# A change to a kernel

A Trainium2 kernel in Tile for eight cores. Each change is traced through the code before it is run; then its result is given, and at the end why.

## The reference

~~~python
import numpy as np
import jax
import jax.numpy as jnp
def _softmax(x, axis=-1):
    return jax.nn.softmax(x, axis=axis)
def _gelu(x):
    return jax.nn.gelu(x, approximate=True)
def _silu(x):
    return jax.nn.silu(x)
def _sigmoid(x):
    return jax.nn.sigmoid(x)
def _layernorm(x, axis=-1, eps=1e-5):
    m = jnp.mean(x, axis=axis, keepdims=True)
    v = jnp.var(x, axis=axis, keepdims=True)
    return (x - m) / jnp.sqrt(v + eps)
def _scatter_add(tgt, idx, src, axis=0):
    return tgt.at[idx].add(src)
def _segment_sum(src, seg, n):
    return jax.ops.segment_sum(src, seg, n)
kernel_name = 'mk_adj_preln_d2_adj_512_ff51d0'
def setup_float32(seed: int = 0):
    np.random.seed(seed)
    _w = jnp.asarray
    def _rec_inputs():
        import jax
        import jax.numpy as jnp
        _gk = jax.random.key(0)
        x = -0.000125 + 0.9999 * jax.random.normal(jax.random.fold_in(_gk, 1), (16, 1024, 512), jnp.float32)
        _a = jax.random.bernoulli(jax.random.fold_in(_gk, 2), 0.03125, (1024, 1024))
        _af = _a.astype(jnp.float32)
        adj = _af
        return x, adj
    x, adj = _rec_inputs()
    def _L0_gnn_setup():
        import jax, jax.numpy as jnp
        import numpy as np
        ALPHA = 0.2
        key = jax.random.key(0)
        k0, k1, k2, k3 = jax.random.split(key, 4)
        B, N, C, F = (64, 1024, 512, 512)
        x = jax.random.normal(k0, (B, N, C), dtype=jnp.float32)
        W = jax.random.normal(k1, (C, F), dtype=jnp.float32) * (1.414 / np.sqrt(C + F))
        a = jax.random.normal(k2, (2 * F, 1), dtype=jnp.float32) * (1.414 / np.sqrt(2 * F + 1))
        beta = jnp.ones((1,), dtype=jnp.float32)
        mask = (jax.random.uniform(k3, (N, N)) < 0.3).astype(jnp.float32)
        return {'x': x, 'W': W, 'a': a, 'beta': beta, 'mask': mask}
    _L0_gnn_all = _L0_gnn_setup()
    _L0_gnn_in = {k: v for k, v in _L0_gnn_all.items() if k in ('W', 'a', 'beta', )}
    del _L0_gnn_all
    def _L1_gnn_setup():
        import jax, jax.numpy as jnp
        import numpy as np
        B, N, D, O = (8, 4096, 512, 512)
        key = jax.random.key(0)
        k1, k2, k3, k4 = jax.random.split(key, 4)
        x = jax.random.normal(k1, (B, N, D), dtype=jnp.float32)
        adj = jax.random.uniform(k2, (N, N), dtype=jnp.float32)
        weight = jax.random.normal(k3, (D, O), dtype=jnp.float32) * 0.02
        bias = jax.random.normal(k4, (O,), dtype=jnp.float32) * 0.02
        return {'x': x, 'adj': adj, 'weight': weight, 'bias': bias}
    _L1_gnn_all = _L1_gnn_setup()
    _L1_gnn_in = {k: v for k, v in _L1_gnn_all.items() if k in ('weight', 'bias', )}
    del _L1_gnn_all
    return {
        "x": x,
        "adj": adj,
        "L0_gnn_W": _L0_gnn_in["W"],
        "L0_gnn_a": _L0_gnn_in["a"],
        "L0_gnn_beta": _L0_gnn_in["beta"],
        "L1_gnn_weight": _L1_gnn_in["weight"],
        "L1_gnn_bias": _L1_gnn_in["bias"],
    }
def reference_float32(x, adj, L0_gnn_W, L0_gnn_a, L0_gnn_beta, L1_gnn_weight, L1_gnn_bias):
    import jax
    import jax.numpy as jnp
    def _L0_gnn_ref(x, W, a, beta, mask):
        import jax, jax.numpy as jnp
        import numpy as np
        ALPHA = 0.2
        F_ = W.shape[1]
        h = jnp.einsum('bnc,cf->bnf', x, W)
        a1, a2 = (a[:F_, 0], a[F_:, 0])
        s1 = jnp.einsum('bnf,f->bn', h, a1)
        s2 = jnp.einsum('bnf,f->bn', h, a2)
        e = jax.nn.leaky_relu(s1[:, :, None] + s2[:, None, :], negative_slope=ALPHA)
        e = e * mask[None, :, :]
        att = jax.nn.softmax(e, axis=2)
        h_prime = jnp.einsum('bij,bjf->bif', att, h)
        return jax.nn.elu(h_prime + beta * h)
    def _L1_gnn_ref(x, adj, weight, bias):
        import jax, jax.numpy as jnp
        import numpy as np
        B, N, D, O = (8, 4096, 512, 512)
        y = jnp.einsum('nm,bmd->bnd', adj, x)
        out = jnp.einsum('bnd,do->bno', y, weight) + bias
        return out
    h = jnp.maximum(_layernorm(x, axis=-1), 0.0)
    x = x + _L0_gnn_ref(h, L0_gnn_W, L0_gnn_a, L0_gnn_beta, adj)
    h = jnp.maximum(_layernorm(x, axis=-1), 0.0)
    x = x + _L1_gnn_ref(h, adj, L1_gnn_weight, L1_gnn_bias)
    return x
_drawn_inputs = setup_float32
def setup_float32(seed=0):
    import zlib
    import numpy as np
    out = dict(_drawn_inputs(seed))
    spreads = {}
    factors = {'L0_gnn_a': 8.0, 'L1_gnn_bias': 8.0}
    for name, (base, spread) in spreads.items():
        noise = np.random.default_rng([zlib.crc32(name.encode()), seed]).standard_normal(out[name].shape)
        drawn = base * np.exp(spread * noise) if base else spread * noise
        out[name] = jnp.asarray(drawn.astype(out[name].dtype))
    for name, factor in factors.items():
        out[name] = (out[name] * factor).astype(out[name].dtype)
    return out
def setup_inputs():
    return {k: jnp.asarray(v).astype(jnp.bfloat16) for k, v in setup_float32(0).items()}
def reference(**inputs):
    out = reference_float32(**{k: v.astype(jnp.float32) for k, v in inputs.items()})
    return jax.tree.map(lambda v: v.astype(jnp.bfloat16), out)
~~~

## The kernel

This version passes the check below.

~~~python
import concourse.bass as bass
import concourse.tile as tile
from concourse import mybir
from concourse.libnrt import (
    PhysicalAddress,
    get_dma_mask_from_physical,
    logical_to_physical_core_id,
)
from concourse.masks import make_identity
ACT = mybir.ActivationFunctionType
ALU = mybir.AluOpType
F32 = mybir.dt.float32
BF16 = mybir.dt.bfloat16
ENG = mybir.EngineType
P = 128
NT = 8
C = 512
KC = 4
EPS = 1e-5
SLOPE = 0.2
PR = {
    "ap": ["DVE", "DVE", "DVE", "POOL", "DVE", "POOL", "DVE", "POOL"],
    "va": ([0, 1] * 4, [0, 1] * 4),
    "prep": -209,
    "tail": 196,
    "xb": (517, 501),
    "ln": -432,
    "lnd": 157,
    "s1": 211,
    "h1": 374,
    "h1d": 178,
    "adj": -1301,
    "sm1": -1045,
    "sm1d": -122,
    "att1": -420,
    "l1": (0, -106, 312, 401),
    "ev": ["DVE", "ACT", "ACT", "DVE", "DVE", "DVE", "DVE", "DVE"],
    "h0": -343,
    "lm": ([0, 1, 0, 0, 0, 0, 0, 1], [0, 1, 0, 0, 1, 1, 1, 1]),
    "ue": ([1, 0, 0, 0, 0, 0, 0, 0], [0, 0, 0, 1, 0, 0, 0, 0]),
    "he": (["ACT", "DVE", "DVE", "ACT", "ACT", "DVE", "ACT", "DVE"], ["DVE", "DVE", "ACT", "ACT", "ACT", "DVE", "ACT", "ACT"]),
}
class Token:
    def __init__(self, res):
        self.res, self.left = res, 0
class Op:
    def __init__(self, eng, dur, prio, fn, deps, acq, use, lag=0.0):
        self.lag = lag
        self.eng, self.dur, self.prio, self.fn = eng, dur, prio, fn
        self.deps = [d for d in deps if d is not None]
        self.acq, self.use = acq, use
        self.end = None
class Plan:
    LAT = 0.13
    def __init__(self, slots):
        self.free = dict(slots)
        self.ops = []
    def token(self, res):
        return Token(res)
    def add(self, eng, dur, prio, fn, deps=(), acq=(), use=(), lag=0.0):
        op = Op(eng, dur, prio, fn, deps, list(acq), list(use), lag)
        for tk in op.use:
            tk.left += 1
        self.ops.append(op)
        return op
    def order(self):
        import heapq
        users = {}
        missing = {}
        for op in self.ops:
            missing[op] = len(op.deps)
            for d in op.deps:
                users.setdefault(d, []).append(op)
        ready_at = {op: 0.0 for op in self.ops}
        engines = {op.eng: 0.0 for op in self.ops}
        waiting = {e: [] for e in engines}
        for op in self.ops:
            if missing[op] == 0:
                waiting[op.eng].append(op)
        now, events, out, seq = 0.0, [], [], 0
        pending = []
        while len(out) < len(self.ops):
            for ev in [p for p in pending if p[0] <= now + 1e-9]:
                pending.remove(ev)
                self.free[ev[1]] += 1
            for e in engines:
                if engines[e] > now + 1e-9:
                    continue
                best = None
                for op in waiting[e]:
                    if ready_at[op] > now + 1e-9 or any(self.free[t.res] <= 0 for t in op.acq):
                        continue
                    if best is None or op.prio < best.prio:
                        best = op
                if best is None:
                    continue
                waiting[e].remove(best)
                for t in best.acq:
                    self.free[t.res] -= 1
                best.start, best.end = now, now + best.dur
                engines[e] = best.end
                heapq.heappush(events, best.end)
                out.append(best)
                for t in best.use:
                    t.left -= 1
                    t.last = max(getattr(t, "last", 0.0), best.end + best.lag)
                    if t.left == 0:
                        pending.append((t.last + self.LAT, t.res))
                        heapq.heappush(events, t.last + self.LAT)
                for u in users.get(best, ()):
                    missing[u] -= 1
                    lat = best.lag + (0.07 if u.eng == e else self.LAT)
                    ready_at[u] = max(ready_at[u], best.end + lat)
                    heapq.heappush(events, best.end + lat)
                    if missing[u] == 0:
                        waiting[u.eng].append(u)
            if len(out) == len(self.ops):
                break
            nxt = None
            while events:
                t = heapq.heappop(events)
                if t > now + 1e-9:
                    nxt = t
                    break
            assert nxt is not None, "no group can start"
            now = nxt
        self.span = max(op.end for op in self.ops)
        return out
def input_shard_spec():
    return {"x": (("core_a", "core_b", "hbm"), None, None)}
def kernel(tc: tile.TileContext, ins: dict, outs: list) -> None:
    nc = tc.nc
    x, adj, w0 = ins["x"], ins["adj"], ins["L0_gnn_W"]
    avec, beta = ins["L0_gnn_a"], ins["L0_gnn_beta"]
    w1, bias = ins["L1_gnn_weight"], ins["L1_gnn_bias"]
    out = outs[0]
    groups = [list(range(8))]
    from contextlib import ExitStack
    with ExitStack() as es:
        pool = lambda name, bufs=1, **kw: es.enter_context(tc.sbuf_pool(name=name, bufs=bufs, **kw))
        const = pool("const")
        persist = pool("persist")
        arena = pool("arena")
        arena2 = pool("arena2")
        small = pool("small", 6)
        dram = es.enter_context(tc.tile_pool(name="dram", bufs=1, space=bass.MemoryType.DRAM))
        s2d = dram.tile([2 * NT, P], F32, name="s2d")
        work = pool("work", 2)
        ps = es.enter_context(tc.psum_pool(name="ps", bufs=7))
        ps_s = es.enter_context(tc.psum_pool(name="ps_s", bufs=1))
        xg = [[persist.tile([P, 2, C], BF16, name=f"x{b}_{g}") for g in range(4)] for b in range(2)]
        xt = [[xg[b][t // 2][:, t % 2, :] for t in range(NT)] for b in range(2)]
        a_sb = const.tile([P, 2, 4], BF16, name="a_sb")
        beta_b = const.tile([P, 1], BF16, name="beta_b")
        w1s = const.tile([P, KC, C], BF16, name="w1s")
        bias_b = arena.tile([P, C], BF16, name="bias_b", offset=43008)
        biasm1 = const.tile([P, C], F32, name="biasm1")
        adjT = persist.tile([P, NT, 1024], BF16, name="adjT")
        hn2 = [[persist.tile([P, C], BF16, name=f"hn2{b}_{t}") for t in range(NT)] for b in range(2)]
        hnT = [[arena.tile([P, KC, 512], BF16, name=f"hnT{b}_{g}", offset=(2 * b + g) * 4096) for g in range(2)] for b in range(2)]
        wT = arena.tile([P, KC, 4, P], BF16, name="wT", offset=16384)
        w0s = arena.tile([P, KC, C], BF16, name="w0s", offset=36864)
        adjg = [arena2.tile([P, 2, 1024], BF16, name=f"adj{g}", offset=4096 * g) for g in range(4)]
        adjs = [adjg[t // 2][:, t % 2, :] for t in range(NT)]
        h = [
            [arena.tile([P, C], BF16, name=f"h0_{t}", offset=20480 + 1024 * t) for t in range(NT)],
            [arena2.tile([P, C], BF16, name=f"h1_{t}", offset=16384 + 1024 * t) for t in range(NT)],
        ]
        s28 = [arena.tile([P, 1024], F32, name="s28_0", offset=28672), arena2.tile([P, 1024], F32, name="s28_1", offset=24576)]
        s22 = [arena.tile([P, 1024], F32, name="s22_0", offset=32768), arena2.tile([P, 1024], F32, name="s22_1", offset=28672)]
        s1 = [const.tile([P, 2, NT], F32, name=f"s1_{b}") for b in range(2)]
        ident = const.tile([P, P], BF16, name="ident")
        mv1 = [const.tile([P, NT, 2], F32, name=f"mv1_{b}") for b in range(2)]
        identb = const.tile([P, P], BF16, name="identb")
        identf = arena.tile([P, P], F32, name="identf", offset=40960)
        mhalf = const.tile([P, 8], F32, name="mhalf")
        beta_f = const.tile([P, 1], F32, name="beta_f")
        v_sb = const.tile([P, KC, 2], BF16, name="v_sb")
        v2b = arena.tile([P, KC, P], BF16, name="v2b", offset=44032)
        N_L, N_P, N_PT = 3, 3, 4
        ring = {"L": (32768, 4096, N_L), "Pm": (32768 + 4096 * N_L, 2048, N_P), "PT": (32768 + 4096 * N_L + 2048 * N_P, 2048, N_PT)}
        turns = {k: 0 for k in ring}
        def rotating(kind, shape, dt):
            base, size, n = ring[kind]
            k = turns[kind]
            turns[kind] += 1
            return arena2.tile(shape, dt, name=f"{kind}{k}", offset=base + size * (k % n))
        pl = Plan({"bk": 7, "sps": 1, "hn": 3, "L": N_L, "Pm": N_P, "PT": N_PT, "t": 2, "r": 2, "u": 2, "x1p": 5, "yT": 2, "ost": 3})
        add, token = pl.add, pl.token
        def load(at, dst, srcap, prio):
            return add("IN%d" % prio, at, 0, lambda: nc.sync.dma_start(out=dst, in_=srcap))
        loads = []
        clock = [2.0]
        def queue(dst, srcap, us):
            clock[0] += us
            loads.append((dst, srcap))
            return add("IN%d" % len(loads), clock[0], 0, None)
        ld_x = [[None] * NT, [None] * NT]
        def load_x(b, g, n):
            for k in range(n):
                srcap = x[b, (2 * g + k * 2 // n) * P : (2 * g + (k + 1) * 2 // n) * P, :].rearrange("(t p) c -> p t c", p=P)
                o = queue(xg[b][g][:, k * 2 // n : (k + 1) * 2 // n, :], srcap, 0.78 / n)
                for t in range(k * 2 // n, (k + 1) * 2 // n):
                    ld_x[b][2 * g + t] = o
        load_x(0, 0, 2)
        load_x(0, 1, 1)
        ld_w0 = queue(w0s[:], w0[:, :].rearrange("(k p) f -> p k f", p=P), 1.5)
        ld_a = queue(a_sb[:], avec[:, :].rearrange("(s p k) o -> p s (k o)", s=2, k=4), 0.05)
        load_x(0, 2, 1)
        load_x(0, 3, 1)
        ld_beta = queue(beta_b[:], beta[:].partition_broadcast(P), 0.05)
        ld_adj = []
        for g in range(4):
            o = queue(adjg[g][:], adj[2 * g * P : (2 * g + 2) * P, :].rearrange("(t p) m -> p t m", p=P), 1.55)
            ld_adj += [o, o]
        for g in range(4):
            load_x(1, g, 1)
        ld_bias = queue(bias_b[:], bias[:].partition_broadcast(P), 0.4)
        ld_w1 = queue(w1s[:], w1[:, :].rearrange("(k p) f -> p k f", p=P), 1.5)
        add("SP", clock[0] - 4.0, -2000, None)
        V = {}
        def mk_const():
            make_identity(nc, ident[:])
            nc.gpsimd.tensor_copy(identf[:], ident[:])
            nc.gpsimd.memset(mhalf[:], -0.5)
        o_const = add("POOL", 1.0, -1000, mk_const)
        o_beta = add("POOL", 0.2, -900, lambda: nc.gpsimd.tensor_copy(beta_f[:], beta_b[:]), [ld_beta])
        o_beta = add("POOL", 0.35, -900, lambda: nc.gpsimd.tensor_scalar(identb[:], ident[:], beta_f[:], 0.0, op0=ALU.mult, op1=ALU.add), [o_beta, o_const])
        o_bias = add("POOL", 1.45, 60, lambda: nc.gpsimd.tensor_scalar(biasm1[:], bias_b[:], -1.0, None, op0=ALU.add), [ld_bias])
        def prep_v():
            w0k = w0s.rearrange("p c (q k) -> p c k q", k=4)
            evs = []
            for ct in range(KC):
                tk = token("bk")
                def tr(ct=ct):
                    V["wtp", ct] = ps.tile([P, NT, P], BF16, tag="bank", name="bank")
                    for k in range(4):
                        nc.tensor.transpose(V["wtp", ct][:, k, :], w0k[:, ct, k, :], ident[:])
                o = add("PE", 0.4, -480 + ct, tr, [ld_w0, o_const], [tk], [tk])
                evs.append(add("ACT", 0.5, -480 + ct, lambda ct=ct: nc.scalar.copy(wT[:, ct], V["wtp", ct][:, 0:4, :]), [o], [], [tk]))
            tk = token("sps")
            def mmv():
                V["vps"] = ps_s.tile([P, KC, 2], F32, name="sps")
                for ct in range(KC):
                    for k in range(4):
                        nc.tensor.matmul(V["vps"][:, ct, :], lhsT=wT[:, ct, k, :], rhs=a_sb[:, :, k], start=(k == 0), stop=(k == 3))
            o = add("PE", 1.0, -470, mmv, evs + [ld_a], [tk], [tk])
            o1 = add("DVE", 0.1, -470, lambda: nc.vector.tensor_copy(v_sb[:], V["vps"][:]), [o], [], [tk])
            o2 = add("DVE", 0.4, -469, lambda: nc.vector.tensor_copy(v2b[:], v_sb[:, :, 1:2].to_broadcast([P, KC, P])), [o1])
            return o1, o2
        def stats(keys, srcs, prio, depss):
            n, key0, os_ = len(keys), keys[0], []
            for q, key in enumerate(keys):
                def f(q=q, key=key):
                    if q == 0:
                        if key0[0] == "ln1":
                            V[key0, "mvs"] = mv1[key0[1]][:, key0[2] : key0[2] + n, :]
                        else:
                            V[key0, "mvs"] = small.tile([P, n, 2], F32, name="mvs")
                    V[key, "mv"] = V[key0, "mvs"][:, q, :]
                    st = V[key, "st"] = small.tile([P, 6], F32, name="st")
                    nc.vector.bn_stats(st[:], srcs[q]())
                o = add("DVE", 0.61, prio, f, list(depss[q]) + os_[:1])
                def f2(key=key):
                    nc.vector.bn_aggr(V[key, "mv"], V[key, "st"][:])
                os_.append(add("DVE", 0.09, prio, f2, [o]))
            def f3():
                ve = V[key0, "ve"] = small.tile([P, n], F32, name="ve")
                nc.vector.tensor_scalar(ve[:], V[key0, "mvs"][:, :, 1], EPS, None, op0=ALU.add)
            o = add("DVE", 0.07, prio, f3, os_)
            def f4():
                rs = V[key0, "rss"] = small.tile([P, n], F32, name="rss")
                nc.gpsimd.tensor_tensor(rs[:], V[key0, "ve"][:], mhalf[:, 0:n], op=ALU.pow)
            o = add("POOL", 0.51, prio, f4, [o, o_const])
            def f5():
                nm = V[key0, "nms"] = small.tile([P, n], F32, name="nms")
                nc.vector.scalar_tensor_tensor(nm[:], V[key0, "mvs"][:, :, 0], -1.0, V[key0, "rss"][:], op0=ALU.mult, op1=ALU.mult)
                for q, key in enumerate(keys):
                    V[key, "rs"], V[key, "nmr"] = V[key0, "rss"][:, q : q + 1], nm[:, q : q + 1]
            return add("DVE", 0.07, prio, f5, [o])
        o_hnT = [[None] * NT, [None] * NT]
        def lh(b, t, k):
            return hnT[b][t // 4][:, k, (t % 4) * P : (t % 4 + 1) * P]
        def ln1(b, ts, prio, engs):
            keys = [("ln1", b, t) for t in ts]
            o = stats(keys, [lambda t=t: xt[b][t] for t in ts], prio, [[ld_x[b][t]] for t in ts])
            for k, t in enumerate(ts):
                ln1_tile(b, t, prio + k, engs[k], keys[k], o)
        def ln1_tile(b, t, prio, apply_eng, key, o):
            tkh = token("hn")
            def ap():
                hn = V[key, "hn"] = work.tile([P, C], BF16, name="hn", bufs=3)
                mv, rs, nm = V[key, "mv"], V[key, "rs"], V[key, "nmr"]
                if apply_eng == "ACT":
                    nc.scalar.activation(hn[:], xt[b][t], ACT.Identity, bias=nm, scale=rs)
                elif apply_eng == "POOL":
                    nc.gpsimd.tensor_scalar(hn[:], xt[b][t], rs, nm, op0=ALU.mult, op1=ALU.add)
                else:
                    nc.vector.tensor_scalar(hn[:], xt[b][t], rs, nm, op0=ALU.mult, op1=ALU.add)
            if b == 1:
                def ap():
                    hn = V[key, "hn"] = work.tile([P, C], BF16, name="hn", bufs=3)
                    nc.scalar.activation(hn[:], xt[b][t], ACT.Relu, bias=V[key, "nmr"], scale=V[key, "rs"])
                o = add("ACT", 0.72, prio, ap, [o], [tkh], [tkh])
                dst = hnT[b][t // 4][:, :, (t % 4) * P : (t % 4 + 1) * P]
                o_hnT[b][t] = add("SP", 1.16, prio, lambda: nc.sync.dma_start_transpose(out=dst, in_=V[key, "hn"][:]), [o], [], [tkh], lag=2.0)
                return
            o = add(apply_eng, {"ACT": 0.72, "POOL": 0.65, "DVE": 0.33}[apply_eng], prio, ap, [o], [tkh], [tkh])
            tk = token("bk")
            def tr():
                tp = V[key, "tp"] = ps.tile([P, NT, P], BF16, tag="bank", name="bank")
                for k in range(KC):
                    nc.tensor.transpose(tp[:, k, :], V[key, "hn"][:, k * P : (k + 1) * P], ident[:])
            o = add("PE", 0.3, prio, tr, [o, o_const], [tk], [tk, tkh])
            dst = hnT[b][t // 4][:, :, (t % 4) * P : (t % 4 + 1) * P]
            o_hnT[b][t] = add("ACT", 0.49, prio, lambda: nc.scalar.activation(dst, V[key, "tp"][:, 0:4, :], ACT.Relu), [o], [], [tk])
        def smm(b, prio, ov1, ov2):
            oo = []
            for g in range(2):
                tk = token("bk")
                def f(g=g):
                    sp = V["s2", b, g] = ps.tile([P, 512], F32, tag="bank", name="bank")
                    for k in range(KC):
                        nc.tensor.matmul(sp[:], lhsT=v2b[:, k, :], rhs=hnT[b][g][:, k, :], start=(k == 0), stop=(k == KC - 1))
                o = add("PE", 1.06, prio + g, f, o_hnT[b][4 * g : 4 * g + 4] + [ov2], [tk], [tk])
                oo.append(add("ACT", 0.5, prio + g, lambda g=g: nc.scalar.mul(s22[b][:, g * 512 : (g + 1) * 512], V["s2", b, g][:], SLOPE), [o], [], [tk]))
                oo.append(add("DVE", 0.6, prio + g, lambda g=g: nc.vector.tensor_scalar(s28[b][:, g * 512 : (g + 1) * 512], V["s2", b, g][:], 1.0 - SLOPE, None, op0=ALU.mult), [o], [], [tk]))
            oo += scol(b, prio + 2, ov1, 1)[1]
            return oo
        def scol(b, prio, ov1, n):
            tk, o = token("sps"), []
            for t in range(NT):
                def f(t=t):
                    if t == 0:
                        V["s1", b] = ps_s.tile([P, NT, 2], F32, name="sps")
                    for k in range(KC):
                        nc.tensor.matmul(V["s1", b][:, t, 0:n], lhsT=lh(b, t, k), rhs=v_sb[:, k, 0:n], start=(k == 0), stop=(k == KC - 1))
                o.append(add("PE", 0.25, prio, f, [o_hnT[b][t], ov1] + o[:1], [tk] if t == 0 else [], [tk]))
            o1 = add("DVE", 0.08, prio, lambda: nc.vector.tensor_copy(s1[b][:, 0], V["s1", b][:, :, 0]), o, [], [tk])
            o2 = add("DVE", 0.08, prio, lambda: nc.vector.tensor_scalar(s1[b][:, 1], V["s1", b][:, :, 0], SLOPE, None, op0=ALU.mult), o, [], [tk])
            if n == 1:
                return o, [o1, o2]
            def f():
                V["s2c"] = arena.tile([P, 2, NT], F32, name="s2c", offset=41984)
                nc.vector.tensor_scalar(V["s2c"][:, 0], V["s1", b][:, :, 1], 1.0 - SLOPE, None, op0=ALU.mult)
            o3 = add("DVE", 0.08, prio, f, o, [], [tk])
            o4 = add("DVE", 0.08, prio, lambda: nc.vector.tensor_scalar(V["s2c"][:, 1], V["s1", b][:, :, 1], SLOPE, None, op0=ALU.mult), [o3], [], [tk])
            return [o3, o4], [o1, o2]
        def smm_dram(b, prio, ov1):
            o, oo = scol(b, prio, ov1, 2)
            tk = token("bk")
            def f():
                V["s2t"] = ps.tile([2 * NT, P], F32, tag="bank", name="bank")
                nc.tensor.transpose(V["s2t"][:], V["s2c"].rearrange("p a t -> p (a t)"), identf[:])
            o = add("PE", 0.3, prio, f, o + [o_const], [tk], [tk])
            def f():
                V["s2r"] = arena.tile([2 * NT, P], F32, name="s2r", offset=41472)
                nc.scalar.copy(V["s2r"][:], V["s2t"][:])
            o = add("ACT", 0.2, prio, f, [o], [], [tk])
            o = add("SP", 0.38, prio, lambda: nc.sync.dma_start(out=s2d[:], in_=V["s2r"][:]), [o], lag=1.8)
            row = s2d[:, :].rearrange("(a t) p -> a (t p)", a=2)
            o_a = add("SP", 0.38, prio, lambda: nc.sync.dma_start(out=s28[b][:], in_=row[0].partition_broadcast(P)), [o], lag=3.0)
            o_b = add("SP", 0.38, prio, lambda: nc.sync.dma_start(out=s22[b][:], in_=row[1].partition_broadcast(P)), [o], lag=4.2)
            return oo + [o_a, o_b]
        o_h = [[None] * NT, [None] * NT]
        def hmm(b, t, prio, eng):
            tk = token("bk")
            def f():
                hp = V["hp", b, t] = ps.tile([P, C], F32, tag="bank", name="bank")
                for k in range(KC):
                    nc.tensor.matmul(hp[:], lhsT=lh(b, t, k), rhs=w0s[:, k, :], start=(k == 0), stop=(k == KC - 1))
            o = add("PE", 1.06, prio, f, [o_hnT[b][t], ld_w0], [tk], [tk])
            cp = nc.scalar.copy if eng == "ACT" else nc.vector.tensor_copy
            o_h[b][t] = add(eng, 0.5 if eng == "ACT" else 0.61, prio, lambda: cp(h[b][t][:], V["hp", b, t][:]), [o], [], [tk])
        def sm(b, i, prio, o_s, ev_eng):
            tkL, tkP, tkT, tkt = token("L"), token("Pm"), token("PT"), token("bk")
            if PR["lm"][b][i] == 1:
                def f():
                    L = V["L", b, i] = rotating("L", [P, 1024], F32)
                    nc.vector.tensor_scalar(L[:], s28[b][:], s1[b][:, 0, i : i + 1], s1[b][:, 1, i : i + 1], op0=ALU.add, op1=ALU.max)
                o = add("DVE", 0.72, prio + PR["prep"], f, o_s, [tkL], [tkL])
                o = add("POOL", 2.3, prio, lambda: nc.gpsimd.tensor_tensor(V["L", b, i][:], V["L", b, i][:], s22[b][:], op=ALU.add), [o])
            else:
                def f():
                    L = V["L", b, i] = rotating("L", [P, 1024], F32)
                    if PR["lm"][b][i] == 2:
                        nc.scalar.activation(L[:], s28[b][:], ACT.Identity, bias=s1[b][:, 0, i : i + 1])
                    else:
                        nc.gpsimd.tensor_scalar(L[:], s28[b][:], 1.0, s1[b][:, 0, i : i + 1], op0=ALU.mult, op1=ALU.add)
                if PR["lm"][b][i] == 2:
                    o = add("ACT", 1.05, prio + PR["prep"], f, o_s, [tkL], [tkL])
                else:
                    o = add("POOL", 1.12, prio + PR["prep"], f, o_s, [tkL], [tkL])
                def f():
                    L = V["L", b, i]
                    nc.vector.scalar_tensor_tensor(L[:], L[:], s1[b][:, 1, i : i + 1], s22[b][:], op0=ALU.max, op1=ALU.add)
                o = add("DVE", 1.2, prio, f, [o])
            def f():
                L = V["L", b, i]
                m = V["m", b, i] = small.tile([P, 1], F32, name="m")
                nc.vector.tensor_tensor_reduce(L[:], L[:], adjs[i], 1.0, -3.0e38, ALU.mult, ALU.max, m[:])
            o = add("DVE", 1.15, prio, f, [o, ld_adj[i]])
            def f():
                nm = V["nm", b, i] = small.tile([P, 1], F32, name="nm")
                nc.vector.tensor_scalar(nm[:], V["m", b, i][:], -1.0, None, op0=ALU.mult)
            o = add("DVE", 0.07, prio - 5, f, [o])
            def f():
                Pm = V["Pm", b, i] = rotating("Pm", [P, 1024], BF16)
                Z = V["Z", b, i] = small.tile([P, 1], F32, name="Z")
                nc.scalar.activation(Pm[:], V["L", b, i][:], ACT.Exp, bias=V["nm", b, i][:], accum_out=Z[:])
            o_e = add("ACT", 1.14, prio, f, [o], [tkP], [tkL, tkP])
            def f():
                blk = V["Pm", b, i][:, i * P : (i + 1) * P]
                nc.vector.scalar_tensor_tensor(blk, identb[:], V["Z", b, i][:], blk, op0=ALU.mult, op1=ALU.add)
            o_d = add("DVE", 0.27, prio - 5, f, [o_e, o_beta])
            def f():
                rz = V["rz", b, i] = small.tile([P, 1], F32, name="rz", bufs=10)
                nc.vector.reciprocal(rz[:], V["Z", b, i][:])
            o_rz = add("DVE", 0.08, prio - 4, f, [o_e])
            if ev_eng == "SP":
                def f():
                    PT = V["PT", b, i] = rotating("PT", [P, NT, P], BF16)
                    nc.sync.dma_start_transpose(out=PT[:], in_=V["Pm", b, i][:])
                return add("SP", 1.18, prio - 5, f, [o_d], [tkT], [tkP, tkT], lag=2.0), o_rz, tkT
            def f():
                tp = V["tp", b, i] = ps.tile([P, NT, P], BF16, tag="bank", name="bank")
                for j in range(NT):
                    nc.tensor.transpose(tp[:, j, :], V["Pm", b, i][:, j * P : (j + 1) * P], ident[:])
            o = add("PE", 0.55, prio - 5, f, [o_d, o_const], [tkt, tkT], [tkt, tkP])
            def f():
                PT = V["PT", b, i] = rotating("PT", [P, NT, P], BF16)
                (nc.scalar.copy if ev_eng == "ACT" else nc.vector.tensor_copy)(PT[:], V["tp", b, i][:])
            o = add(ev_eng, 0.91 if ev_eng == "ACT" else 0.61, prio - 5, f, [o], [], [tkt, tkT])
            return o, o_rz, tkT
        o_hn2 = [[None] * NT, [None] * NT]
        o_x1b = [[None] * NT, [None] * NT]
        o_att = [[None] * NT, [None] * NT]
        def att(b, i, prio, smr, pe_prio=None):
            o_pt, o_rz, tkT = smr
            tkm, tkt, tkr, tku, tkx = token("bk"), token("t"), token("r"), token("u"), token("x1p")
            def f():
                zp = V["zp", b, i] = ps.tile([P, C], F32, tag="bank", name="bank")
                for j in range(NT):
                    nc.tensor.matmul(zp[:], lhsT=V["PT", b, i][:, j, :], rhs=h[b][j][:], start=(j == 0), stop=(j == NT - 1))
            o_att[b][i] = o = add("PE", 2.12, pe_prio if pe_prio is not None else prio, f, [o_pt] + o_h[b], [tkm], [tkm, tkT])
            def f():
                t_ = V["t", b, i] = work.tile([P, C], F32, name="t_")
                nc.scalar.activation(t_[:], V["zp", b, i][:], ACT.Exp, scale=V["rz", b, i][:])
            o1 = add("ACT", 0.58, prio, f, [o, o_rz], [tkt], [tkm, tkt])
            def f():
                r_ = V["r", b, i] = work.tile([P, C], F32, name="r_")
                nc.scalar.activation(r_[:], V["zp", b, i][:], ACT.Relu, scale=V["rz", b, i][:])
            o2 = add("ACT", 0.58, prio, f, [o, o_rz], [tkr], [tkm, tkr])
            va = PR["va"][b][i] and not PR["ue"][b][i]
            if PR["ue"][b][i]:
                def f():
                    u_ = V["u", b, i] = work.tile([P, C], F32, name="u_")
                    nc.gpsimd.tensor_scalar(u_[:], V["t", b, i][:], 1.0, 0.0, op0=ALU.min, op1=ALU.max)
                o = add("POOL", 0.65, prio + PR["tail"], f, [o1], [tku], [tkt, tku])
                o = add("POOL", 1.13, prio + PR["tail"], lambda: nc.gpsimd.tensor_tensor(V["u", b, i][:], V["u", b, i][:], V["r", b, i][:], op=ALU.add), [o, o2], [], [tkr, tku])
            else:
                def f():
                    u_ = V["u", b, i] = work.tile([P, C], F32, name="u_")
                    su = None
                    if va:
                        su = V["su", b, i] = small.tile([P, 1], F32, name="su")[:]
                    nc.vector.scalar_tensor_tensor(u_[:], V["t", b, i][:], 1.0, V["r", b, i][:], op0=ALU.min, op1=ALU.add, accum_out=su)
                o = add("DVE", 0.67 if va else 0.61, prio + PR["tail"], f, [o1, o2], [tku], [tkt, tkr, tku])
            o_u = o
            def f():
                x1p = V["x1p", b, i] = work.tile([P, C], F32, name="x1p", bufs=5)
                nc.gpsimd.tensor_tensor(x1p[:], V["u", b, i][:], xt[b][i], op=ALU.add)
            o_x = add("POOL", 1.13, prio + PR["tail"], f, [o], [tkx], [tku, tkx])
            key = ("ln2", b, i)
            if va:
                pr = prio + PR["tail"]
                def f():
                    nm = V[key, "nmean"] = small.tile([P, 1], F32, name="nmean")
                    nc.vector.tensor_scalar(nm[:], V["su", b, i], -1.0 / C, mv1[b][:, i, 0:1], op0=ALU.mult, op1=ALU.subtract)
                o = add("DVE", 0.07, pr, f, [o_u])
                def f():
                    q = V[key, "ssq"] = small.tile([P, 1], F32, name="ssq")
                    nc.scalar.activation(hn2[b][i][:], V["x1p", b, i][:], ACT.Square, bias=V[key, "nmean"][:], accum_out=q[:])
                o = add("ACT", 0.72, pr, f, [o, o_x])
                def f():
                    ve = V[key, "ve"] = small.tile([P, 1], F32, name="ve")
                    nc.vector.tensor_scalar(ve[:], V[key, "ssq"][:], 1.0 / C, EPS, op0=ALU.mult, op1=ALU.add)
                o = add("DVE", 0.07, pr, f, [o])
                def f():
                    rs = V[key, "rst"] = small.tile([P, 1], F32, name="rss")
                    V[key, "rs"] = rs[:]
                    nc.gpsimd.tensor_tensor(rs[:], V[key, "ve"][:], mhalf[:, 0:1], op=ALU.pow)
                o = add("POOL", 0.51, pr, f, [o])
                def f():
                    nm = small.tile([P, 1], F32, name="nms")
                    V[key, "nmr"] = nm[:]
                    nc.vector.tensor_tensor(nm[:], V[key, "nmean"][:], V[key, "rs"], op=ALU.mult)
                o = add("DVE", 0.07, pr, f, [o])
            else:
                o = stats([key], [lambda: V["x1p", b, i][:]], prio + PR["tail"], [[o_x]])
            o_hn2[b][i] = add("ACT", 0.72, prio + PR["tail"], lambda: nc.scalar.activation(hn2[b][i][:], V["x1p", b, i][:], ACT.Relu, bias=V[key, "nmr"], scale=V[key, "rs"]), [o], [], [tkx])
            o_x1b[b][i] = add("POOL", 1.24, PR["xb"][b] + i, lambda: nc.gpsimd.tensor_tensor(xt[b][i], V["x1p", b, i][:], biasm1[:], op=ALU.add), [o_x, o_bias], [], [tkx])
        recv = [
            [arena.tile([P, 7, 2, C], BF16, name=f"recv0_{q}", offset=q * 14336) for q in range(4)],
            [arena2.tile([P, 7, 2, C], BF16, name=f"recv1_{q}", offset=q * 14336) for q in range(4)],
        ]
        ov = out[:, :, :].rearrange("(r b) (q t p) c -> b q p r t c", b=2, t=2, p=P)
        live = {}
        def open_coll(k):
            if k == 1:
                live.pop(0).close()
            live[k] = ExitStack()
            bufs = recv[0][0:3] if k == 0 else [recv[0][3]] + recv[1]
            V["c", k] = live[k].enter_context(tc.collective(replica_groups=groups, shared_outs=[r[:] for r in bufs], sems=3 if k == 0 else 10, alternate_barrier_sems=True))
        def flat(ap):
            return ap[:, 0, :] if ap.shape[1] == 1 else ap.rearrange("p t c -> p (t c)")
        def send(b, q, t0, nt, ch=None):
            cs = slice(0, C) if ch is None else slice(ch * 256, ch * 256 + 256)
            st, rv = V["ost", b, q, t0][:, 0:nt, cs], recv[b][q][:, :, t0 : t0 + nt, cs]
            if b == 0 and q < 3:
                c = V["c", 0]
                sem = c.sems[q]
            else:
                c = V["c", 1]
                sem = c.sems[8 if b == 0 else 2 * q + t0 + 2 * (ch or 0)]
            for arm in tc.SwitchCoreId([ENG.Pool, ENG.SP], n=256):
                base = arm.logical - arm.logical % 8
                rank = arm.logical % 8
                phys = lambda r: logical_to_physical_core_id(base + r, arm.node_id_4)
                if rank == 0:
                    c.wait_entry_barrier(synchronizes=[])
                    nc.sync.dma_start(out=ov[b, q, :, 0, t0 : t0 + nt, cs], in_=st)
                    total = sum(bin(get_dma_mask_from_physical(phys(r), phys(0))).count("1") for r in range(1, 8))
                    c.wait_inc(sem, total, acquire=[rv])
                    for t in range(nt):
                        nc.sync.dma_start(out=ov[b, q, :, 1:4, t0 + t, cs], in_=rv[:, 0:3, t])
                        nc.sync.dma_start(out=ov[b, q, :, 4:8, t0 + t, cs], in_=rv[:, 3:7, t])
                else:
                    dst = PhysicalAddress.from_phys(phys(0))
                    c.remote_dma(
                        flat(rv[:, rank - 1]),
                        flat(st),
                        remote_sem=sem,
                        pid=dst.pnc,
                        routing_id=dst.rid,
                        dma_engine_mask=get_dma_mask_from_physical(phys(rank), phys(0)),
                    )
        o_adjT = []
        def adj_t(j, prio):
            f = lambda: nc.sync.dma_start_transpose(out=adjT[:, :, j * P : (j + 1) * P], in_=adjs[j])
            o_adjT.append(add("SP", 1.18, prio, f, [ld_adj[j]], lag=2.0))
        o_open = [None, None]
        o_send = []
        def layer1(b, q, t0, nt, prio, halves=False):
            tky, tko = token("yT"), token("ost")
            n0, nn = q * 256 + t0 * P, nt * P
            ev = []
            for dh in range(2):
                tk = token("bk")
                def f(dh=dh):
                    yp = V["yp", b, q, t0, dh] = ps.tile([P, 2, 256], F32, tag="bank", name="bank")
                    for d2 in range(2):
                        d = 2 * dh + d2
                        for m in range(NT):
                            nc.tensor.matmul(yp[:, d2, 0:nn], lhsT=hn2[b][m][:, d * P : (d + 1) * P], rhs=adjT[:, m, n0 : n0 + nn], start=(m == 0), stop=(m == NT - 1))
                o = add("PE", 1.06 * nt, prio, f, o_hn2[b] + o_adjT, [tk] + ([tky] if dh == 0 else []), [tk])
                def f(dh=dh):
                    if dh == 0:
                        V["yT", b, q, t0] = work.tile([P, KC, 256], BF16, name="yT")
                    nc.scalar.copy(V["yT", b, q, t0][:, 2 * dh : 2 * dh + 2, 0:nn], V["yp", b, q, t0, dh][:, :, 0:nn])
                o = add("ACT", 0.07 + 0.21 * nt, prio - 500, f, [o] + ev, [], [tk, tky])
                ev.append(o)
            if halves:
                tks = token("ost")
                for ch in range(2):
                    tk = token("bk")
                    cs = slice(ch * 256, ch * 256 + 256)
                    def f(ch=ch, cs=cs):
                        op = V["op", b, q, t0, ch] = ps.tile([P, C], F32, tag="bank", name="bank")
                        for d in range(KC):
                            nc.tensor.matmul(op[:, 0:256], lhsT=V["yT", b, q, t0][:, d, 0:P], rhs=w1s[:, d, cs], start=(d == 0), stop=(d == KC - 1))
                    o = add("PE", 0.53, prio + 0.5 + 0.1 * ch, f, ev + [ld_w1], [tk], [tk, tky])
                    def f(ch=ch, cs=cs):
                        if ch == 0:
                            V["ost", b, q, t0] = work.tile([P, 2, C], BF16, name="ost", bufs=3)
                        nc.vector.tensor_tensor(V["ost", b, q, t0][:, 0, cs], V["op", b, q, t0, ch][:, 0:256], xt[b][2 * q + t0][:, cs], op=ALU.add)
                    o = add("DVE", 0.36, prio - 500, f, [o, o_x1b[b][2 * q + t0]], [tks] if ch == 0 else [], [tk, tks])
                    o = add("POOL", 0.3, prio - 2000, lambda ch=ch: send(b, q, t0, 1, ch), [o, o_open[1]], [], [tks], lag=2.9)
                    o_send.append(o)
                    add("OUT", 1.5, prio, None, [o])
                return
            fin = []
            for t in range(nt):
                tk = token("bk")
                def f(t=t):
                    op = V["op", b, q, t0 + t] = ps.tile([P, C], F32, tag="bank", name="bank")
                    for d in range(KC):
                        nc.tensor.matmul(op[:], lhsT=V["yT", b, q, t0][:, d, t * P : (t + 1) * P], rhs=w1s[:, d, :], start=(d == 0), stop=(d == KC - 1))
                o = add("PE", 1.06, prio + 0.5, f, ev + [ld_w1], [tk], [tk, tky])
                def f(t=t):
                    if t == 0:
                        V["ost", b, q, t0] = work.tile([P, 2, C], BF16, name="ost", bufs=3)
                    nc.vector.tensor_tensor(V["ost", b, q, t0][:, t, :], V["op", b, q, t0 + t][:], xt[b][2 * q + t0 + t], op=ALU.add)
                fin.append(add("DVE", 0.66, prio - 500, f, [o, o_x1b[b][2 * q + t0 + t]] + fin, [tko] if t == 0 else [], [tk, tko]))
            o = add("POOL", 0.3, prio - 2000, lambda: send(b, q, t0, nt), fin + [o_open[0 if b == 0 and q < 3 else 1]], [], [tko], lag=1.7 + 2.4 * nt)
            o_send.append(o)
            add("OUT", 2.9 * nt, prio, None, [o])
        ln1(0, [0], -500, PR["ap"][0:1])
        ln1(0, [1], -499, PR["ap"][1:2])
        ov1, ov2 = prep_v()
        for g in range(1, 4):
            ln1(0, [2 * g, 2 * g + 1], -500 + 2 * g, PR["ap"][2 * g : 2 * g + 2])
        os0 = smm(0, -400, ov1, ov2)
        for t in range(NT):
            hmm(0, t, PR["h0"] + t, PR["he"][0][t])
        for i in range(NT):
            att(0, i, 10 * i, sm(0, i, 10 * i, os0, "SP"))
        for g in range(2):
            ln1(1, range(4 * g, 4 * g + 4), PR["ln"] + PR["lnd"] * g, [""] * 4)
        os1 = smm_dram(1, PR["s1"], ov1)
        for t in range(NT):
            hmm(1, t, PR["h1"] + PR["h1d"] * t, PR["he"][1][t])
        for t in range(NT):
            adj_t(t, PR["adj"] + t)
        o_open[0] = add("POOL", 0.3, -1000, lambda: open_coll(0), o_att[0] + o_h[0] + o_h[1] + os0 + os1 + o_adjT, lag=3.0)
        sm1 = [sm(1, i, PR["sm1"] + PR["sm1d"] * i, os1, PR["ev"][i]) for i in range(NT)]
        for i in range(NT):
            att(1, i, 150 + i, sm1[i], pe_prio=PR["att1"] + 10 * i)
        for q in range(3):
            layer1(0, q, 0, 2, 300 + PR["l1"][q])
        o_open[1] = add("POOL", 0.3, -1000, lambda: open_coll(1), o_att[1] + o_h[1] + o_send, lag=3.0)
        layer1(0, 3, 0, 2, 300 + PR["l1"][3])
        for q in range(4):
            for t in range(2):
                layer1(1, q, t, 1, 500 + 2 * q + t, q == 3 and t == 1)
        order = pl.order()
        for dst, srcap in loads:
            nc.sync.dma_start(out=dst, in_=srcap)
        with tc.manual_schedule(engines={ENG.PE, ENG.DVE, ENG.Activation, ENG.Pool, ENG.SP}):
            for op in order:
                if op.fn is not None:
                    op.fn()
            live.pop(1).close()
~~~

## The check

Each version is built for the chip and then run in the instruction-level simulator with its race detector on. The run must end, and the outputs must be finite and agree with the reference within bounds. A version can fail by a data race, a semaphore race, a deadlock, NaN or inf, wrong values, a read of memory that it has not written, or a refusal by the build. The simulator fills memory that was never written with NaN and refuses most reads of bytes that still belong to an earlier tile. Tile gives a tile its slot at its first write; tiles of one tag take their slots in the order in which the code first writes them, while other ready work may be reordered; a deadlock over slots is found when the kernel is built. The race detector takes semaphore waits and drains, with what follows from them, as order. Queue order serves between TensorE's matmuls and transposes, except in the row-tile case below; on another engine it does not order a compute instruction's write after an earlier compute instruction's read, whatever the distance. It also counts as data races, when nothing orders them, two engines on one PSUM bank and 32-partition quadrant, reads included; two matmuls from different row tiles of one tiling mode into one bank and quadrant; and two Pool instructions in which different Q7 cores both read or both write the same 16 partitions, the cores being counted from each operand's start partition. A wait on an engine's compute instruction covers its earlier compute instructions. Most reads of SBUF or PSUM bytes last written under another tensor's name are refused, padding included.

## Change 1, to the kernel above

~~~diff
--- before.py
+++ after.py
@@ -19,26 +19,28 @@
 EPS = 1e-5
 SLOPE = 0.2
 PR = {
-    "ap": ["DVE", "DVE", "DVE", "POOL", "DVE", "POOL", "DVE", "POOL"],
-    "va": ([0, 1] * 4, [0, 1] * 4),
-    "prep": -209,
-    "tail": 196,
-    "xb": (517, 501),
-    "ln": -432,
-    "lnd": 157,
-    "s1": 211,
-    "h1": 374,
-    "h1d": 178,
-    "adj": -1301,
-    "sm1": -1045,
-    "sm1d": -122,
-    "att1": -420,
-    "l1": (0, -106, 312, 401),
-    "ev": ["DVE", "ACT", "ACT", "DVE", "DVE", "DVE", "DVE", "DVE"],
-    "h0": -343,
-    "lm": ([0, 1, 0, 0, 0, 0, 0, 1], [0, 1, 0, 0, 1, 1, 1, 1]),
-    "ue": ([1, 0, 0, 0, 0, 0, 0, 0], [0, 0, 0, 1, 0, 0, 0, 0]),
-    "he": (["ACT", "DVE", "DVE", "ACT", "ACT", "DVE", "ACT", "DVE"], ["DVE", "DVE", "ACT", "ACT", "ACT", "DVE", "ACT", "ACT"]),
+    "early": (0, 1),
+    "part": 150,
+    "ap": ["ACT", "POOL", "DVE", "POOL", "POOL", "POOL", "ACT", "POOL"],
+    "va": ([0, 0, 0, 1, 0, 0, 0, 0], [0, 1, 0, 1, 1, 1, 0, 0]),
+    "prep": -678,
+    "tail": 143,
+    "xb": (1220, 465),
+    "ln": -234,
+    "lnd": 309,
+    "s1": 363,
+    "h1": -855,
+    "h1d": 1483,
+    "adj": -1364,
+    "sm1": -225,
+    "sm1d": -1016,
+    "att1": -414,
+    "l1": (106, 447, 357, 482),
+    "ev": ["DVE", "DVE", "DVE", "ACT", "DVE", "ACT", "ACT", "DVE"],
+    "h0": 141,
+    "lm": ([2, 0, 1, 0, 0, 1, 2, 2], [0, 1, 1, 2, 1, 2, 0, 1]),
+    "ue": ([1, 0, 1, 0, 0, 0, 0, 0], [0, 0, 1, 0, 0, 0, 1, 0]),
+    "he": (["DVE", "ACT", "ACT", "ACT", "ACT", "ACT", "ACT", "ACT"], ["ACT", "DVE", "ACT", "DVE", "DVE", "ACT", "DVE", "ACT"]),
 }
 class Token:
     def __init__(self, res):
@@ -54,6 +56,7 @@
     LAT = 0.13
     def __init__(self, slots):
         self.free = dict(slots)
+        self.names = {k: list(range(n)) for k, n in slots.items()}
         self.ops = []
     def token(self, res):
         return Token(res)
@@ -82,7 +85,8 @@
         while len(out) < len(self.ops):
             for ev in [p for p in pending if p[0] <= now + 1e-9]:
                 pending.remove(ev)
-                self.free[ev[1]] += 1
+                self.free[ev[1].res] += 1
+                self.names[ev[1].res].append(ev[1].slot)
             for e in engines:
                 if engines[e] > now + 1e-9:
                     continue
@@ -97,6 +101,7 @@
                 waiting[e].remove(best)
                 for t in best.acq:
                     self.free[t.res] -= 1
+                    t.slot = self.names[t.res].pop(0)
                 best.start, best.end = now, now + best.dur
                 engines[e] = best.end
                 heapq.heappush(events, best.end)
@@ -105,7 +110,7 @@
                     t.left -= 1
                     t.last = max(getattr(t, "last", 0.0), best.end + best.lag)
                     if t.left == 0:
-                        pending.append((t.last + self.LAT, t.res))
+                        pending.append((t.last + self.LAT, t))
                         heapq.heappush(events, t.last + self.LAT)
                 for u in users.get(best, ()):
                     missing[u] -= 1
@@ -179,12 +184,9 @@
         v2b = arena.tile([P, KC, P], BF16, name="v2b", offset=44032)
         N_L, N_P, N_PT = 3, 3, 4
         ring = {"L": (32768, 4096, N_L), "Pm": (32768 + 4096 * N_L, 2048, N_P), "PT": (32768 + 4096 * N_L + 2048 * N_P, 2048, N_PT)}
-        turns = {k: 0 for k in ring}
-        def rotating(kind, shape, dt):
+        def rotating(kind, token, shape, dt):
             base, size, n = ring[kind]
-            k = turns[kind]
-            turns[kind] += 1
-            return arena2.tile(shape, dt, name=f"{kind}{k}", offset=base + size * (k % n))
+            return arena2.tile(shape, dt, name=f"{kind}{token.slot}", offset=base + size * token.slot)
         pl = Plan({"bk": 7, "sps": 1, "hn": 3, "L": N_L, "Pm": N_P, "PT": N_PT, "t": 2, "r": 2, "u": 2, "x1p": 5, "yT": 2, "ost": 3})
         add, token = pl.add, pl.token
         def load(at, dst, srcap, prio):
@@ -203,11 +205,10 @@
                 for t in range(k * 2 // n, (k + 1) * 2 // n):
                     ld_x[b][2 * g + t] = o
         load_x(0, 0, 2)
-        load_x(0, 1, 1)
+        for g in range(1, 4):
+            load_x(0, g, 1)
         ld_w0 = queue(w0s[:], w0[:, :].rearrange("(k p) f -> p k f", p=P), 1.5)
         ld_a = queue(a_sb[:], avec[:, :].rearrange("(s p k) o -> p s (k o)", s=2, k=4), 0.05)
-        load_x(0, 2, 1)
-        load_x(0, 3, 1)
         ld_beta = queue(beta_b[:], beta[:].partition_broadcast(P), 0.05)
         ld_adj = []
         for g in range(4):
@@ -376,13 +377,13 @@
             tkL, tkP, tkT, tkt = token("L"), token("Pm"), token("PT"), token("bk")
             if PR["lm"][b][i] == 1:
                 def f():
-                    L = V["L", b, i] = rotating("L", [P, 1024], F32)
+                    L = V["L", b, i] = rotating("L", tkL, [P, 1024], F32)
                     nc.vector.tensor_scalar(L[:], s28[b][:], s1[b][:, 0, i : i + 1], s1[b][:, 1, i : i + 1], op0=ALU.add, op1=ALU.max)
                 o = add("DVE", 0.72, prio + PR["prep"], f, o_s, [tkL], [tkL])
                 o = add("POOL", 2.3, prio, lambda: nc.gpsimd.tensor_tensor(V["L", b, i][:], V["L", b, i][:], s22[b][:], op=ALU.add), [o])
             else:
                 def f():
-                    L = V["L", b, i] = rotating("L", [P, 1024], F32)
+                    L = V["L", b, i] = rotating("L", tkL, [P, 1024], F32)
                     if PR["lm"][b][i] == 2:
                         nc.scalar.activation(L[:], s28[b][:], ACT.Identity, bias=s1[b][:, 0, i : i + 1])
                     else:
@@ -405,7 +406,7 @@
                 nc.vector.tensor_scalar(nm[:], V["m", b, i][:], -1.0, None, op0=ALU.mult)
             o = add("DVE", 0.07, prio - 5, f, [o])
             def f():
-                Pm = V["Pm", b, i] = rotating("Pm", [P, 1024], BF16)
+                Pm = V["Pm", b, i] = rotating("Pm", tkP, [P, 1024], BF16)
                 Z = V["Z", b, i] = small.tile([P, 1], F32, name="Z")
                 nc.scalar.activation(Pm[:], V["L", b, i][:], ACT.Exp, bias=V["nm", b, i][:], accum_out=Z[:])
             o_e = add("ACT", 1.14, prio, f, [o], [tkP], [tkL, tkP])
@@ -419,7 +420,7 @@
             o_rz = add("DVE", 0.08, prio - 4, f, [o_e])
             if ev_eng == "SP":
                 def f():
-                    PT = V["PT", b, i] = rotating("PT", [P, NT, P], BF16)
+                    PT = V["PT", b, i] = rotating("PT", tkT, [P, NT, P], BF16)
                     nc.sync.dma_start_transpose(out=PT[:], in_=V["Pm", b, i][:])
                 return add("SP", 1.18, prio - 5, f, [o_d], [tkT], [tkP, tkT], lag=2.0), o_rz, tkT
             def f():
@@ -428,7 +429,7 @@
                     nc.tensor.transpose(tp[:, j, :], V["Pm", b, i][:, j * P : (j + 1) * P], ident[:])
             o = add("PE", 0.55, prio - 5, f, [o_d, o_const], [tkt, tkT], [tkt, tkP])
             def f():
-                PT = V["PT", b, i] = rotating("PT", [P, NT, P], BF16)
+                PT = V["PT", b, i] = rotating("PT", tkT, [P, NT, P], BF16)
                 (nc.scalar.copy if ev_eng == "ACT" else nc.vector.tensor_copy)(PT[:], V["tp", b, i][:])
             o = add(ev_eng, 0.91 if ev_eng == "ACT" else 0.61, prio - 5, f, [o], [], [tkt, tkT])
             return o, o_rz, tkT
@@ -551,6 +552,13 @@
             o_adjT.append(add("SP", 1.18, prio, f, [ld_adj[j]], lag=2.0))
         o_open = [None, None]
         o_send = []
+        def f_acc(b, q, t0, dh, m, n0, nn):
+            if m == 0:
+                V["yp", b, q, t0, dh] = ps.tile([P, 2, 256], F32, tag="bank", name="bank")
+            yp = V["yp", b, q, t0, dh]
+            for d2 in range(2):
+                d = 2 * dh + d2
+                nc.tensor.matmul(yp[:, d2, 0:nn], lhsT=hn2[b][m][:, d * P : (d + 1) * P], rhs=adjT[:, m, n0 : n0 + nn], start=(m == 0), stop=(m == NT - 1), skip_group_check=True)
         def layer1(b, q, t0, nt, prio, halves=False):
             tky, tko = token("yT"), token("ost")
             n0, nn = q * 256 + t0 * P, nt * P
@@ -558,17 +566,22 @@
             for dh in range(2):
                 tk = token("bk")
                 def f(dh=dh):
-                    yp = V["yp", b, q, t0, dh] = ps.tile([P, 2, 256], F32, tag="bank", name="bank")
-                    for d2 in range(2):
-                        d = 2 * dh + d2
-                        for m in range(NT):
-                            nc.tensor.matmul(yp[:, d2, 0:nn], lhsT=hn2[b][m][:, d * P : (d + 1) * P], rhs=adjT[:, m, n0 : n0 + nn], start=(m == 0), stop=(m == NT - 1))
-                o = add("PE", 1.06 * nt, prio, f, o_hn2[b] + o_adjT, [tk] + ([tky] if dh == 0 else []), [tk])
+                    for m in range(NT):
+                        f_acc(b, q, t0, dh, m, n0, nn)
+                if b == 0 and q in PR["early"]:
+                    o = None
+                    for m in range(NT):
+                        first = m == 0
+                        o = add("PE", 0.133 * nt, (prio if m == NT - 1 else PR["part"] + 40 * q + 10 * dh + m), lambda m=m, dh=dh: f_acc(b, q, t0, dh, m, n0, nn), [o_hn2[b][m], o] + o_adjT, [tk] if first else [], [tk])
+                    o_pe = o
+                else:
+                    o_pe = add("PE", 1.06 * nt, prio, f, o_hn2[b] + o_adjT, [tk] + ([tky] if dh == 0 else []), [tk])
+                o = o_pe
                 def f(dh=dh):
                     if dh == 0:
                         V["yT", b, q, t0] = work.tile([P, KC, 256], BF16, name="yT")
                     nc.scalar.copy(V["yT", b, q, t0][:, 2 * dh : 2 * dh + 2, 0:nn], V["yp", b, q, t0, dh][:, :, 0:nn])
-                o = add("ACT", 0.07 + 0.21 * nt, prio - 500, f, [o] + ev, [], [tk, tky])
+                o = add("ACT", 0.07 + 0.21 * nt, prio - 500, f, [o] + ev, [tky] if dh == 0 and b == 0 and q in PR["early"] else [], [tk, tky])
                 ev.append(o)
             if halves:
                 tks = token("ost")
~~~

### Trace

1. The diff, hunk by hunk.
 - `PR`: new `early`, `part`; other tables retuned; `lm` value 2 now occurs.
 - `Plan`: `names` lists slot numbers per resource; `pending` carries the token; `t.slot` is popped at acquisition.
 - `rotating`: offset and name from `token.slot` rather than a turn counter; touches arena2 bytes of `L`, `Pm`, `PT`.
 - Loads: x groups 2 and 3 move before `w0s` and `a_sb`.
 - `sm`: passes `tkL`, `tkP`, `tkT`.
 - `f_acc`: one m step of the layer-1 product, both d2 halves, tag `bank`, `skip_group_check=True`.
 - `layer1`: m is now the outer loop everywhere; for b=0, q in (0, 1) the eight steps are separate PE ops, and `tky` is taken by the ACT copy.

2. Slots. Does every token reaching `rotating` have a slot? `order()` runs to the end before any `op.fn()`. `tkL` is in the acquire list of each first `L` writer, `tkP` in that of the Exp, `tkT` in that of the SP transpose or of the PE transpose before the copy. With three `L` slots, `names["L"]` starts [0,1,2]; the first three acquisitions get offsets 32768, 36864, 40960; the fourth gets whichever number was appended by a release. The `free` count gates each pop, so the list is never empty there. A slot returns only after all `use` ops of its token, so two live tiles never share an offset in the plan. Repeated names such as `L0` refer to the same bytes with the same shape and type. Closed by `t.slot = self.names[t.res].pop(0)` beside the decrement.

3. `lm` 2: `nc.scalar.activation(L[:], s28[b][:], ACT.Identity, bias=s1[b][:, 0, i : i + 1])`. Input and output are SBUF fp32 [128,1024], bias is [128,1]; legal for ScalarE. Writers of `s28` and `s1` are in `o_s`. The next DVE op depends on it. Closes.

4. Loads. `ld_w0` and `ld_a` still precede their readers as dependencies, and `queue` numbers engines consistently with the issue order. Moving x earlier only delays `prep_v`. Closes.

5. Early ops and resources. Could the plan stall? q=0 and q=1 with dh=0, 1 hold up to four of seven banks, starting when `o_hn2[0][0]` and all `o_adjT` exist. Three banks remain for `zp`, transposes and `hmm`, each of which needs one at a time and releases it through its ACT or DVE readers. `yT` is taken by the dh=0 copy and freed after the projection matmuls, which need one more bank and `ost`; no op takes `yT` and then needs a fresh accumulator to wait for a `yT` holder, apart from q=2's dh=1, which needs one bank from the free three. The sends of q 0 to 2 need only `o_open[0]`. No cycle appears; the exact heap order cannot be formed by hand.

6. Operand sources of the early steps. Step m needs `o_hn2[b][m]`, which is the final Relu into `hn2[b][m]`, after the Square that uses the same tile as scratch in the `va` branch. The step also waits on all of `o_adjT`. So step m reads finished data. Closes at `[o_hn2[b][m], o] + o_adjT`.

7. Is the accumulation itself still right? The tile is `ps.tile([P, 2, 256], F32)`: 2 × 256 × 4 = 2048 bytes, exactly one bank. d2=0 owns fp32 columns 0-255, d2=1 columns 256-511. Each output covers 128 partitions, all four quadrants. The old order ran d2=0 for m=0..7 and only then started d2=1, so the first group had finished adding when the second start came.

8. The new order for dh=0, nn=256:
 - m=0, d2=0: `start=True`. Bits of the whole bank cleared; columns 0-255 overwritten with term 0, their bits set.
 - m=0, d2=1: `start=True` again in the same bank. The Trainium skill's PSUM page states that a first matmul clears the bits over the whole 2 KiB bank in the quadrants written, data kept. Bits of columns 0-255 become clear; columns 256-511 get term 0 and set bits.
 - m=1, d2=0: `start=False`, bits clear on columns 0-255, so term 1 overwrites term 0 and sets the bits.
 - m=1, d2=1: bits set, term 1 added.
 - m=4: both halves add.
 - m=7: d2=0 holds terms 1..7, d2=1 holds terms 0..7.
 The same page names this case: two groups open in one bank and quadrant cannot both use the start flag, and no error is raised.

9. Could anything restore term 0? `f_acc` gives no condition on d2 in `start=(m == 0)`; no memset or other matmul writes the tile. The ACT copy takes `V["yp", b, q, t0, dh][:, :, 0:nn]` as it stands. For nn=128 (b=1) the columns are 0-127 and 256-383 of the same bank, so the clearing is identical. `skip_group_check=True` asks for no objection to the interleaved groups, so a group check is not what stops it. Since the non-early branch also calls `f_acc` with m outer, every q, t0, dh and both batches are affected, on every schedule.

10. Size of the loss. Feature blocks d=0 and d=2 of `yT`, 256 of 512 features, miss nodes 0-127, one eighth of the neighbours. With density 0.03125 a row has about 32 neighbours, 4 of them dropped. The relu of a layer norm averages near 0.4, so a missing feature is about 1.6 out of 13. Through weights of spread 0.02 over 256 features the error is near 16 × 0.02 × 1.6 to 2, roughly 0.5 to 0.6, against outputs of spread a few units. That is far beyond bf16 rounding. All values remain finite.

11. Does the overwrite read anything unwritten or race? All matmuls run on TensorE in issue order with full 128-row operands, so no row-tile conflict; every column copied has been written. No NaN arises from it.

12. Weighing. The certain fault is the second start in one bank, met in every layer-1 group, silent at build and in the race detector, visible in the comparison. A slot stall from the retuned order in step 5, or from the `small` tags, is possible but nothing printed shows one. The forecast is finite wrong values.

Verdict before the run: it gives wrong values (chance of passing: 4 in 100).

### Result

The version gave wrong values.

~~~text
AssertionError: relative error 1.018542e-01 > 2e-2
assert 0.10185422371268323 < 0.02
~~~

## Trying a fix

Step 8 found this fault: the second `start=(m == 0)` in one bank loses term 0 of the d2=0 half, which gives the relative error 0.10185 against the bound 0.02. A repair must clear each bank's bits only once.

~~~diff
--- before.py
+++ after.py
@@ -559,5 +559,5 @@
             for d2 in range(2):
                 d = 2 * dh + d2
-                nc.tensor.matmul(yp[:, d2, 0:nn], lhsT=hn2[b][m][:, d * P : (d + 1) * P], rhs=adjT[:, m, n0 : n0 + nn], start=(m == 0), stop=(m == NT - 1), skip_group_check=True)
+                nc.tensor.matmul(yp[:, d2, 0:nn], lhsT=hn2[b][m][:, d * P : (d + 1) * P], rhs=adjT[:, m, n0 : n0 + nn], start=(m == 0 and d2 == 0), stop=(m == NT - 1), skip_group_check=True)
         def layer1(b, q, t0, nt, prio, halves=False):
             tky, tko = token("yT"), token("ost")
~~~

The one start clears the whole bank, so the d2=1 matmul of m=0 finds clear bits and overwrites its disjoint columns; steps 1 to 7 then add in both halves. The early and late paths share `f_acc`, so both are mended. The schedule and slots stay as they ran. The remaining risk is a complaint about an accumulating first write into columns 256-511, or a second value error, though one lost term in half the features accounts for the size seen. Chance of passing: 92 in 100.

The patched version passed the check.

The pass confirms step 8. The patch cures the fault, adds no order and gives up nothing of the change; it was not run on a chip. "A repair must clear each bank's bits only once" is too strong: the kernel before the change cleared each bank twice and passed, since its first group was complete. `prep_v` and `scol` also finish each group before the next starts, so they need no mending.

## Why change 1 failed

The rule, from the Trainium skill's PSUM page, is that a starting matmul clears the written-bits of its whole 2 KiB bank in its quadrants, so two groups open there cannot both start. Before the change all eight `m` of one `d2` ran before the next `d2` started, so the cleared group had nothing left to add. The page's measurement makes the failing version wrong on a chip too, silently.

The trace in hindsight. The forecast was right. Step 8 decided it, by following the bits through m = 0 and m = 1; step 9 rightly extended it to every group. The counts in step 10 (32 neighbours, 4 dropped, 256 of 512 features) agree with the code.

Step 5 is false in "apart from q=2's dh=1": every layer-1 group outside `PR["early"]` takes `tky` with its dh=0 PE op. Those are q = 2 and q = 3 of batch 0 and all eight groups of batch 1, ten in all. Step 4's "only delays `prep_v`" is too narrow as well: `hmm` lists `ld_w0` among its dependencies, so the later load can delay it too, though the result does not turn on that.

Step 5 admitted that the heap order was not formed. The run reached the comparison, and the patched version passed with the same plan, so the stall doubts of steps 5 and 12 are settled for the simulator. Step 9's reading of `skip_group_check=True` was inferred from its name.

To carry over. When a change moves the contraction loop outside a loop over output halves that share one PSUM bank, check that no start flag falls in that bank and quadrant while another group there still has terms to add, because such a start makes the open group's next matmul overwrite its partial sum. With disjoint columns, a start on only the first matmul of the interleaved groups is enough.
